# A change to a kernel

A Trainium2 kernel in raw Bass. Each change is traced through the code before it is run; then its result is given, and at the end why.

## The inputs

From the reference program:

~~~python
kernel_name = 'mk_recurrent_d1_jaxref_r4_60df3b'
~~~

The reference program's inputs, by name, type and shape:

~~~text
L0_attn_x: float32 [8, 512, 256]
L0_attn_w_q: float32 [256, 256]
L0_attn_w_k: float32 [256, 256]
L0_attn_w_v: float32 [256, 256]
L0_ffn_wqkv: float32 [2, 256, 1536]
L0_ffn_q_scale: float32 [2, 64]
L0_ffn_k_scale: float32 [2, 64]
L0_ffn_wo: float32 [2, 512, 256]
L0_ffn_ln_g: float32 [2, 256]
L0_ffn_ln_b: float32 [2, 256]
L0_ffn_w1: float32 [2, 256, 1364]
L0_ffn_b1: float32 [2, 1364]
L0_ffn_w2: float32 [2, 682, 256]
L0_ffn_b2: float32 [2, 256]
~~~

## The kernel

This version passes the check below. Parts that the changes do not touch are left out, as marked.

~~~python
from contextlib import ExitStack
import numpy as np
import concourse.bass as bass
from concourse import mybir
ALU = mybir.AluOpType
ACT = mybir.ActivationFunctionType
AX = mybir.AxisListType
F32 = mybir.dt.float32
F32R = mybir.dt.float32r
BF16 = mybir.dt.bfloat16
P = 128
B, N, D = 8, 512, 256
TT = N // P
KD = D // P
HEADS, DH = 8, 64
INNER = HEADS * DH
HID = int(D * 4 * 2 / 3)
# ... lines 18 to 25 left out
XW = 2 * (N + 4)
X1 = N + 4
NLE = "natural_log_exp_and_others"
def ge(engine, sem, value):
    if not isinstance(value, int) or value > 0:
        engine.wait_ge(sem, value)
def at(ap, i):
    return ap[:, bass.ds(i, 1)]
def x_view(xT, b):
    return xT[:, bass.ds(b, 1), 0:2 * X1].rearrange("p b (k c) -> p (b k) c", k=KD)[:, :, 0:N]
def h_view(xT, b):
    return xT[:, bass.ds(b, 1), 0:2 * (X1 - 1)].rearrange("p b (k c) -> p (b k) c", k=KD)[:, :, 0:N]
def spread(ap, n):
    return ap.unsqueeze(2).broadcast_to([ap.shape[0], ap.shape[1], n, ap.shape[2]])
def along(ap, n):
    return ap.unsqueeze(2).broadcast_to([ap.shape[0], ap.shape[1], n])
# ... lines 42 to 47 left out
class Weights:
    def __init__(self, ctx, nc, io):
        def sb(name, shape, dt=F32):
            return ctx.enter_context(nc.sbuf_tensor("w_" + name, shape, dt))
        self.io = io
        self.wq_hi = sb("wq_hi", [P, KD, 3 * INNER], F32R)
        self.wq_lo = sb("wq_lo", [P, KD, 3 * INNER], F32R)
        self.w1_hi = sb("w1_hi", [P, KD, W1T * P], F32R)
        self.w1_lo = sb("w1_lo", [P, KD, W1T * P], F32R)
        self.wo = sb("wo", [P, INNER // P, D])
        self.w2 = sb("w2", [P, HT, D])
# ... lines 59 to 67 left out
        self.S = {n: ctx.enter_context(nc.semaphore("w_" + n)) for n in names}
# ... lines 69 to 71 left out
    def load_w1(self, sp, layer, stage):
        w1 = self.io["w1"][layer].rearrange("(k p) n -> p k n", p=P)
        sp.wait_ge(self.S["w1pad"], layer + 1)
        for s in range(2):
            sp.dma_start(stage[:, :, s * HFULL * P:(s + 1) * HFULL * P], w1[:, :, s * HID:s * HID + HFULL * P]).then_inc(self.S["w1_in"], 16)
            c = 2 * HFULL * P + s * GATE0
            sp.dma_start(stage[:, :, c:c + HREM], w1[:, :, s * HID + HFULL * P:(s + 1) * HID]).then_inc(self.S["w1_in"], 16)
# ... lines 79 to 105 left out
    def high_wqkv(self, act, layer, stage, k):
        act.wait_ge(self.S[f"wq_in{k}"], 16 * (layer + 1))
        act.activation(self.wq_hi[:, k, :], stage[:, k, :], ACT.Copy).then_inc(self.S["wq_hi"], 1)
    def high_w1(self, act, layer, stage, k):
        act.wait_ge(self.S["w1_in"], 64 * (layer + 1))
        act.wait_ge(self.S["small"], self.SMALL)
        act.activation(self.w1_hi[:, k, :], stage[:, k, :], ACT.Copy, scale=self.gcol[:, layer, k:k + 1]).then_inc(self.S["w1_hi"], 1)
    def low_wqkv(self, dve, layer, stage, k):
        dve.wait_ge(self.S["wq_hi"], KD * layer + k + 1)
        dve.tensor_tensor(self.wq_lo[:, k, :], stage[:, k, :], self.wq_hi[:, k, :].bitcast(F32), ALU.subtract).then_inc(self.S["wq_lo"], 1)
    def low_w1(self, dve, layer, stage, k):
        dve.wait_ge(self.S["w1_hi"], KD * layer + k + 1)
        dve.scalar_tensor_tensor(out=self.w1_lo[:, k, :], in0=stage[:, k, :], scalar=self.gcol[:, layer, k:k + 1],
                                 in1=self.w1_hi[:, k, :].bitcast(F32), op0=ALU.mult, op1=ALU.subtract).then_inc(self.S["w1_lo"], 1)
# ... lines 120 to 129 left out
def attention_block(nc, io, W, xT, ident, identb, epsc):
    ctx = ExitStack()
    with ctx:
        def sb(name, shape, dt=F32):
            return ctx.enter_context(nc.sbuf_tensor(name, shape, dt))
        def pb(name):
            return ctx.enter_context(nc.psum_tensor(name, [P, 512], F32))
# ... lines 137 to 146 stand in the diff
        cosT, sinT, x_in = (tables[:, j * TT * D:(j + 1) * TT * D].rearrange("p (t d) -> p t d", t=TT) for j in range(3))
        stage1 = tables[:, 0:KD * W1T * P].rearrange("p (k n) -> p k n", k=KD)
        scl = sb("a_scl", [P, LAYERS, 2, DH])
        scls = sb("a_scls", [P, LAYERS, 2, DH])
        maskT = sb("a_mask", [P, N], BF16)
        stats = sb("a_stats", [P, TT, 6])
        mv = sb("a_mv", [P, TT, 2])
        spare = sb("a_spare", [P, 1])
        lnv = sb("a_lnv", [P, TT])
        rstd = sb("a_rstd", [P, TT])
        xn = sb("a_xn", [P, TT, D])
        hhi = sb("a_hhi", [P, KD, N], F32R)
        hlo = sb("a_hlo", [P, KD, N], F32R)
        raw = sb("a_raw", [P, 2, QKW])
        t2 = sb("a_t2", [P, 2, QKW])
        rot = sb("a_rot", [P, TT, QKW])
        V = sb("a_v", [P, TT, D])
        QK = sb("a_qk", [P, 2 * KD, N])
        Pr = sb("a_p", [P, TT, N])
        PT = sb("a_pt", [P, TT, N])
        mx = sb("a_mx", [P, TT])
        nb = sb("a_nb", [P, TT])
        sums = sb("a_sums", [P, TT])
        rinv = sb("a_rinv", [P, TT])
        O = sb("a_o", [P, TT, D])
        ring = [pb("a_ring0"), pb("a_ring1")]
        psT = pb("a_psT")
# ... lines 174 to 180 stand in the diff
        start_at_zero(nc, S.values())
        block = ctx.enter_context(nc.Block())
        x_v = io["x"].rearrange("b (t p) d -> b p t d", p=P)
        s_v = io["s"].rearrange("b (t p) d -> b p t d", p=P)
        scale = 1.0 / np.sqrt(D)
# ... lines 186 to 194 stand in the diff
            sp.dma_start(x_in[:, :, :], x_v[0]).then_inc(S["x_in0"], 16)
            for j, w in enumerate(("wq", "wk", "wv")):
                sp.dma_start(wraw[:, KD * j:KD * (j + 1), :], io[w].rearrange("(k p) d -> p k d", p=P)).then_inc(S["w_in"], 16)
            sp.dma_start(cosT[:, :, :], io["acos"]).then_inc(S["c_in"], 16)
            sp.dma_start(sinT[:, :, :], io["asin"]).then_inc(S["c_in"], 16)
            sp.dma_start(maskT[:, :], io["amask"]).then_inc(S["c_in"], 16)
            W.load_small(sp, scl, scls)
# ... lines 202 to 224 stand in the diff
            pool.wait_ge(S["c_in"], 48)
            pool.wait_ge(WS["small"], W.SMALL)
            for l in range(LAYERS):
                for tab, s in ((W.cosT, scl), (W.sinT, scls)):
                    rows = tab[:, l].rearrange("p t j d -> p t (j d)")
                    pool.tensor_tensor(rows, rows, s[:, l].rearrange("p j d -> p (j d)").unsqueeze(1).broadcast_to([P, TT, 2 * DH]), ALU.mult).then_inc(WS["tabs"], 1)
            def step(i, front, back):
                if front:
                    for t in range(TT):
                        ge(pool, S["proj_sb"], TILES * i + t + 1)
                        ge(pool, S["rot_done"], TT * i + t - 1)
                        src = raw[:, t % 2, :].rearrange("p (q c s) -> p q c s", q=2, s=2)
                        dst = t2[:, t % 2, :].rearrange("p (q c s) -> p q c s", q=2, s=2)
                        tab = sinT[:, t, :].rearrange("p (c s) -> p c s", s=2).unsqueeze(1).broadcast_to([P, 2, D // 2, 2])
                        pool.tensor_tensor(dst[:, :, :, 0], src[:, :, :, 1], tab[:, :, :, 0], ALU.mult).then_inc(S["t2_done"], 1)
                        pool.tensor_tensor(dst[:, :, :, 1], src[:, :, :, 0], tab[:, :, :, 1], ALU.mult).then_inc(S["t2_done"], 1)
            pipeline(pool, step)
# ... lines 242 to 252 stand in the diff
                if t < TT:
                    ge(act, S["rot_done"], TT * i + t - 1)
                    act.activation(raw[:, t % 2, :], ring[t % 2][:, :], ACT.Copy).then_inc(S["proj_sb"], 1)
                else:
                    act.activation(V[:, t - TT, :], ring[t % 2][:, 0:D], ACT.Copy).then_inc(S["proj_sb"], 1)
            def norm(i):
                ge(act, S["agg"], i + 1)
                act.activation(lnv[:, :], mv[:, :, 1], ACT.Ln, bias=epsc[:, 0:1]).then_inc(S["lnv"], 1)
                ge(act, S["lnv"], i + 1)
# ... lines 262 to 269 stand in the diff
                act.activation(Pr[:, t, 0:w], psS[t % 2][:, 0:w], ACT.Exp, bias=nb[:, t:t + 1], scale=scale,
                               accum_out=sums[:, t:t + 1]).then_inc(S["exp_done"], 1)
            def out(i, t):
                ge(act, S["o_ps"], TT * (i - 1) + t + 1)
                ge(act, S["rinv_done"], TT * (i - 1) + t + 1)
# ... lines 275 to 288 stand in the diff
                if back:
                    softmax(i, 2)
                    out(i, 0)
                if not front:
                    W.high_wqkv(act, 0, stage_q, 1)
                if front:
                    proj(i, 1)
                if back:
                    softmax(i, 3)
                    out(i, 1)
                if front:
                    proj(i, 2)
                if back:
                    out(i, 2)
                if front:
                    proj(i, 3)
                if back:
                    out(i, 3)
                if not front:
# ... lines 308 to 325 stand in the diff
                ge(dve, S["x_in0"], 16 * (i + 1))
                for t in range(TT):
                    dve.bn_stats(stats[:, t, :], x_in[:, t, :]).then_inc(S["bn"], 1)
                ge(dve, S["bn"], TT * (i + 1))
                dve.memset(spare[:, :], 0.0)
                for t in range(TT):
                    last = dve.bn_aggr(mv[:, t, :], stats[:, t, :])
                last.then_inc(S["agg"], 1)
                ge(dve, S["rstd"], i + 1)
                for t in range(TT):
                    last = dve.tensor_scalar(xn[:, t, :], x_in[:, t, :], mv[:, t, 0:1], rstd[:, t:t + 1], ALU.subtract, ALU.mult)
# ... lines 337 to 348 stand in the diff
                tab = cosT[:, t, :].unsqueeze(1).broadcast_to([P, 2, D])
                dve.tensor_tensor(r, raw[:, t % 2, :].rearrange("p (q d) -> p q d", q=2), tab, ALU.mult).then_inc(S["t1_done"], 1)
                ge(dve, S["t1_done"], TT * i + t + 1)
                ge(dve, S["t2_done"], 2 * (TT * i + t + 1))
                dve.tensor_tensor(rot[:, t, :], rot[:, t, :], t2[:, t % 2, :], ALU.add).then_inc(S["rot_done"], 1)
            def maxima(i, t):
# ... lines 355 to 360 left out
                ge(dve, S["exp_done"], TT * (i - 1) + t + 1)
                dve.reciprocal(rinv[:, t:t + 1], sums[:, t:t + 1]).then_inc(S["rinv_done"], 1)
            def p_copy(i, t):
                w = (t + 1) * P
                ge(dve, S["pT_ps"], TT * (i - 1) + t + 1)
# ... lines 366 to 372 stand in the diff
                    dve.wait_ge(S["t2_done"], 2 * TT * B)
                    dve.memset(stage1[:, :, 2 * HFULL * P:], 0.0).then_inc(WS["w1pad"], 1)
                if back:
# ... lines 376 to 384 stand in the diff
                    p_copy(i, 1)
                if front:
                    rotate(i, 0)
                if back:
                    inverse(i, 2)
                    maxima(i, 3)
                    p_copy(i, 2)
                if front:
                    rotate(i, 1)
                if back:
                    inverse(i, 3)
                    p_copy(i, 3)
                if not front:
                    for k in range(KD):
                        W.low_wqkv(dve, 0, stage_q, k)
                    for k in range(KD):
                        W.low_w1(dve, 0, stage1, k)
                    W.b1_columns(dve, 0, psT)
# ... lines 403 to 422 stand in the diff
                for k in range(KD):
                    for t in range(TT):
                        last = pe.transpose(ring[k][:, t * P:(t + 1) * P], xn[:, t, k * P:(k + 1) * P], ident[:, :])
                last.then_inc(S["xT_ps"], 1)
            def project(i, t):
                c0, w = (0, QKW) if t < TT else (QKW, D)
# ... lines 429 to 435 stand in the diff
                for k in range(KD):
                    for a, w_ in ((hhi, whi), (hhi, wlo), (hlo, whi)):
                        last = pe.matmul(ring[t % 2][:, 0:w], a[:, k, tok], w_[:, k, c0:c0 + w], start=(m == 0), stop=(m == 3 * KD - 1))
                        m += 1
# ... lines 440 to 448 stand in the diff
                ge(pe, S["qkT_sb"], TT * i)
                if t >= 2:
                    ge(pe, S["exp_done"], TT * (i - 1) + t - 1)
                pe.matmul(psS[t % 2][:, 0:w], identb[:, :], maskT[:, N - w:N], start=True, stop=False)
                for k in range(KD):
                    last = pe.matmul(psS[t % 2][:, 0:w], QK[:, k, t * P:(t + 1) * P], QK[:, KD + k, 0:w], start=False, stop=(k == KD - 1))
                last.then_inc(S["s_ps"], 1)
            def p_transposes(i, t):
# ... lines 457 to 459 left out
                for k in range(t + 1):
                    last = pe.transpose(psP[t % 2][:, k * P:(k + 1) * P], Pr[:, t, k * P:(k + 1) * P], ident[:, :])
                last.then_inc(S["pT_ps"], 1)
            def values(i, t):
                ge(pe, S["pT_sb"], TT * (i - 1) + t + 1)
                ge(pe, S["proj_sb"], TILES * i)
                if t:
                    ge(pe, S["o_sb"], TT * (i - 1) + t)
                for k in range(t + 1):
# ... lines 469 to 480 stand in the diff
                if back:
                    scores(i, 2)
                    p_transposes(i, 1)
                    values(i, 0)
                if front:
                    project(i, 1)
                if back:
                    scores(i, 3)
                    p_transposes(i, 2)
                    values(i, 1)
                if front:
                    project(i, 2)
                if back:
                    p_transposes(i, 3)
                    values(i, 2)
                if front:
                    project(i, 3)
                if back:
                    values(i, 3)
# ... lines 500 to 509 stand in the diff
    with ctx, stack:
        def sb(name, shape, dt=F32):
            return ctx.enter_context(nc.sbuf_tensor("l_" + name, shape, dt))
        def pb(name, n=1):
            return ctx.enter_context(nc.psum_tensor("l_" + name, [P, 512 * n], F32))
        def sem(name):
            return ctx.enter_context(nc.semaphore("l_" + name))
        QKW = 2 * INNER
        wq_hi, wq_lo, w1_hi, w1_lo, wo, w2 = W.wq_hi, W.wq_lo, W.w1_hi, W.w1_lo, W.wo, W.w2
        b1col, b2col = W.b1col, W.b2col
        cosT, sinT, maskT = W.cosT, W.sinT, W.maskT
        att = sb("att", [P, 2, B * TT * D])
        def part(half, quarter, quarters=1):
            return att[:, half, quarter * 2 * QKW:(quarter + quarters) * 2 * QKW]
        raw = part(0, 0).rearrange("p (a c) -> p a c", a=2)
        Pr = raw
        tmp = part(0, 1).rearrange("p (a c) -> p a c", a=2)
        sq, t2 = tmp[:, 0, :], tmp[:, 1, :]
        OT = tmp[:, :, :].rearrange("p a (b c) -> p (a b) c", c=N)
        rot = part(1, 0, 2).rearrange("p (a c) -> p a c", a=TT)
        PT = rot
# ... lines 531 to 535 left out
        hhi = sb("hhi", [P, KD, N], F32R)
        hlo = sb("hlo", [P, KD, N], F32R)
        ffn_buf = sb("ffn", [P, 6 + HT, N])
        FW = ffn_buf[:, 0:6, :]
        stage1 = FW[:, :, :].rearrange("p a b -> p (a b)")[:, 0:KD * W1T * P].rearrange("p (k n) -> p k n", k=KD)
        dF, sqF, G = FW[:, 0:2, :], FW[:, 2:4, :], FW[:, 4:6, :]
        fhi = sb("fhi", [P, KD, N], F32R)
        flo = sb("flo", [P, KD, N], F32R)
        rstdF = sb("rstdF", [P, N])
        U = ffn_buf[:, 6:6 + HT, :]
        QT = part(1, 2, 2).rearrange("p (a b c) -> p a b c", a=2, b=INNER // P)
        stage = QT[:, :, :, :].rearrange("p a b c -> p (a b c)")[:, 0:KD * 3 * INNER].rearrange("p (k n) -> p k n", k=KD)
        KT = part(0, 2).rearrange("p (b c) -> p b c", b=INNER // P)
        V = part(0, 3).rearrange("p (t c) -> p t c", t=TT)
# ... lines 550 to 553 left out
        ring = [pb("ring0"), pb("ring1")]
        psS = pb("psS", 2)
        psP = pb("psP", 2)
        psF = pb("psF", 2)
        scores_of = (psS, psF)
        down_of = (psP[:, 0:N], psS[:, 0:N])
        hidden_of = ((psF[:, 0:N], psF[:, N:2 * N]), (ring[0][:, :], ring[1][:, :]))
# ... lines 561 to 565 left out
        S = {n: sem(n) for n in names}
        start_at_zero(nc, S.values())
        WS = W.S
        xs = att[:, :, :].rearrange("p j (b t d) -> p j b t d", b=B, t=TT)
# ... lines 570 to 573 left out
        def pipeline(e, step):
            step(0, 0, None)
            with e.Fori(1, B) as i:
                step(i, 0, 0)
            step(B, 1, 0)
            with e.Fori(B + 1, 2 * B) as i:
                step(i, 1, 1)
            step(2 * B, None, 1)
        @block.sync
        def _(sp):
            sp.wait_ge(S["s_ps"], HEADS * B)
            W.load_wqkv(sp, 1, stage)
            sp.wait_ge(S["wo_ps"], B)
            W.load_wo(sp, 1)
            W.load_w1(sp, 1, stage1)
            sp.wait_ge(S["w2_ps"], KD * B)
            W.load_w2(sp, 1)
            sp.wait_ge(S["wo_ps"], LAYERS * B)
            for half in range(2):
                few = slice(half * B // 2, (half + 1) * B // 2)
# ... lines 594 to 596 left out
        def _(pool):
            def rotate(i, t, l):
                ge(pool, S["proj_sb"], 3 * (TT * i + t) + 2)
                ge(pool, S["rot_done"], TT * i + t)
                for j in range(2):
                    src = raw[:, t % 2, j * INNER:(j + 1) * INNER].rearrange("p (h s d) -> p h s d", h=HEADS, s=2)
                    dst = t2[:, j * INNER:(j + 1) * INNER].rearrange("p (h s d) -> p h s d", h=HEADS, s=2)
                    tab = sinT[:, l, t, j, :].rearrange("p (s d) -> p s d", s=2)
                    for s in range(2):
                        pool.tensor_tensor(dst[:, :, s, :], src[:, :, 1 - s, :],
                                           tab[:, s, :].unsqueeze(1).broadcast_to([P, HEADS, DH // 2]), ALU.mult).then_inc(S["t2_done"], 1)
            def scale_k(i, t):
# ... lines 609 to 611 left out
                kr = heads_of(rot[:, t, INNER:QKW], HEADS)
                pool.tensor_tensor(kr, kr, along(rn[:, t, HEADS:2 * HEADS], DH), ALU.mult).then_inc(S["k_scaled"], 1)
            def step(i, la, lf):
                attn, ffn = la is not None, lf is not None
                turn = attn and ffn and la != lf
                def normalize():
                    ge(pool, S["rstdF_done"], i)
                    pool.tensor_tensor(dF, dF, rstdF[:, :].unsqueeze(1).broadcast_to([P, KD, N]), ALU.mult).then_inc(S["hn_done"], 1)
                if ffn and la != lf:
                    normalize()
                    pool.wait_ge(S["hn_done"], i)
                if attn and la != lf:
                    ge(pool, WS["wq_lo"], KD * (la + 1))
                    pool.memset(QT[DH:P, 0, :, :], 0.0)
                    pool.memset(QT[0:DH, 1, :, :], 0.0).then_inc(S["zeroed"], 1)
                    pool.wait_ge(S["zeroed"], la + 1)
                if attn:
                    for t in range(2):
                        rotate(i, t, la)
                        scale_k(i, t)
                if ffn and la == lf:
                    normalize()
                if attn:
                    rotate(i, 2, la)
                    scale_k(i, 2)
                if ffn:
                    ge(pool, S["f_hi"], i)
                    pool.tensor_tensor(flo[:, :, :], dF, fhi[:, :, :].bitcast(F32), ALU.subtract).then_inc(S["f_lo"], 1)
                if attn:
                    rotate(i, 3, la)
                    scale_k(i, 3)
                    for h in range(HEADS):
                        ge(pool, S["rinv_done"], HEADS * i + h + 1)
                        pr = Pr[:, h % 2, :].rearrange("p (t c) -> p t c", t=TT)
                        pool.tensor_tensor(pr[:, 0, P:2 * P], pr[:, 0, P:2 * P], rinv[:, h % 2, 0:1].broadcast_to([P, P]), ALU.mult)
                        pool.tensor_tensor(pr[:, 1:TT, :], pr[:, 1:TT, :], along(rinv[:, h % 2, 1:TT], 2 * P), ALU.mult).then_inc(S["p_done"], 1)
            pipeline(pool, step)
        @block.scalar
        def _(act):
            act.preload_act_table_set(NLE)
            def copies(i, t):
                for c in range(3):
# ... lines 654 to 657 left out
                    dst = raw[:, t % 2, c * INNER:(c + 1) * INNER] if c < 2 else V[:, t, :]
                    act.activation(dst, ring[(t + c) % 2][:, :], ACT.Copy).then_inc(S["proj_sb"], 1)
# ... lines 660 to 667 left out
            def high(b, n):
                ge(act, S["proj_ps"], 3 * TT * (n - 1))
                act.activation(hhi[:, :, :], h_view(xT, b), ACT.Copy).then_inc(S["h_hi"], 1)
            def q_evac(i, t):
                ge(act, S["qT_ps"], TT * i + t + 1)
                for par in range(2):
                    rows = slice(par * DH, (par + 1) * DH)
                    last = act.activation(QT[rows, par, :, t * P:(t + 1) * P], psS[rows, 0:512].rearrange("p (a c) -> p a c", c=P), ACT.Copy)
# ... lines 676 to 687 left out
            def p_evac(i, h):
                ge(act, S["pT_ps"], HEADS * i + h + 1)
                act.activation(PT[:, h % 2, 0:512], psP[:, 0:512], ACT.Copy).then_inc(S["pT_sb0"], 1)
# ... lines 691 to 699 left out
            def step(i, la, lf):
# ... lines 701 to 705 left out
                def inverse_deviation():
                    ge(act, S["var_ps"], i)
                    act.activation(rstdF[:, :], psF[:, N:2 * N], ACT.Ln, bias=epsc[:, 0:1]).then_inc(S["lnF_done"], 1)
# ... lines 709 to 713 left out
                if turn:
                    act.wait_ge(S["proj_ps"], 3 * TT * B)
                    for k in range(KD):
                        W.high_wqkv(act, 1, stage, k)
# ... lines 718 to 728 left out
                if ffn:
                    ge(act, S["hn_done"], i)
                    act.activation(fhi[:, :, :], dF, ACT.Copy).then_inc(S["f_hi"], 1)
# ... lines 732 to 742 left out
                if attn:
                    act.preload_act_table_set(NLE)
                    high((i + 1) % B, i + 2)
                    for h in range(HEADS + 3):
# ... lines 747 to 750 left out
                        if turn and 4 <= h < 4 + KD:
                            act.wait_ge(S["w1_ps"], HT * B)
                            W.high_w1(act, 1, stage1, h - 4)
                        if h >= 3 and h % 2 == 0:
                            pair = (h - 3) // 2
                            ge(act, S["o_ps"], HEADS // 2 * i + pair + 1)
                            act.activation(OT[:, pair, :], ring[pair % 2][:, :], ACT.Copy).then_inc(S["o_sb"], 1)
            high(0, 1)
            pipeline(act, step)
        @block.vector
        def _(dve):
            dve.memset(U[:, HFULL, :], 0.0)
            def rotate(i, t, l):
# ... lines 764 to 768 left out
                for j in range(2):
                    last = dve.tensor_tensor(heads_of(rot[:, t, j * INNER:(j + 1) * INNER], HEADS),
                                             heads_of(raw[:, t % 2, j * INNER:(j + 1) * INNER], HEADS),
                                             cosT[:, l, t, j, :].unsqueeze(1).broadcast_to([P, HEADS, DH]), ALU.mult)
# ... lines 773 to 775 left out
                dve.tensor_tensor(rot[:, t, :], rot[:, t, :], t2, ALU.add).then_inc(S["rot_done"], 1)
# ... lines 777 to 786 left out
            def low(b, n):
                ge(dve, S["h_hi"], n)
                dve.tensor_tensor(hlo[:, :, :], h_view(xT, b), hhi[:, :, :].bitcast(F32), ALU.subtract).then_inc(S["h_lo"], 1)
            def add_ffn(i, c, l):
                ge(dve, S["w2_ps"], KD * (i - 1) + c + 1)
                xk = xT[:, bass.ds(i - 1 - B * l, 1), c * X1:c * X1 + N]
                dve.scalar_tensor_tensor(out=xk, in0=down_of[c].unsqueeze(1), scalar=b2col[:, l, c:c + 1], in1=xk,
# ... lines 794 to 797 left out
            def step(i, la, lf):
                attn, ffn = la is not None, lf is not None
                turn = attn and ffn and la != lf
                def less_mean():
                    ge(dve, S["mean_ps"], i)
                    for k in range(KD):
                        last = dve.tensor_tensor(dF[:, k], dF[:, k], psF[:, 0:N], ALU.subtract)
# ... lines 805 to 807 left out
                if turn:
                    for k in range(KD):
                        W.low_wqkv(dve, 1, stage, k)
# ... lines 811 to 831 left out
                if turn:
                    ge(dve, S["u_done"], HT * i)
                    dve.memset(stage1[:, :, 2 * HFULL * P:], 0.0).then_inc(WS["w1pad"], 1)
                if attn:
                    low((i + 1) % B, i + 2)
                if not attn:
                    add_ffn(i, 0, lf)
                else:
                    ge(dve, S["sc_done"], i + 1)
                    for h in range(HEADS + 2):
# ... lines 842 to 849 left out
                        if h >= 2:
                            ge(dve, S["pT_ps"], HEADS * i + h - 1)
                            dve.tensor_copy(PT[:, h % 2, 512:896], psP[:, 512:896]).then_inc(S["pT_sb1"], 1)
# ... lines 853 to 857 left out
                        if turn and 4 <= h < 4 + KD:
                            W.low_w1(dve, 1, stage1, h - 4)
                if ffn:
                    add_ffn(i, 1, lf)
                if attn:
                    ge(dve, S["wo_ps"], i + 1)
                    for k in range(KD):
                        xk = xT[:, bass.ds(i - B * la, 1), k * X1:k * X1 + N]
                        dve.tensor_tensor(xk, xk, psP[:, k * N:(k + 1) * N].unsqueeze(1), ALU.add).then_inc(S["x_attn"], 1)
                    if turn:
                        W.b1_columns(dve, 1, psF)
                    ge(dve, S["x_attn"], KD * (i + 1))
                    dve.tensor_scalar(dF, h_view(xT, i - B * la), 1.0, None, ALU.mult).then_inc(S["h_ready"], 1)
            low(0, 1)
            pipeline(dve, step)
        @block.tensor
        def _(pe):
            def project(i, t):
                for c in range(3):
                    n = 3 * (TT * i + t) + c
                    if t == 0 and c == 0:
                        ge(pe, S["h_lo"], i + 1)
                    elif t or c > 1:
                        ge(pe, S["proj_sb"], n - 1)
                    m = 0
                    for k in range(KD):
                        for a, w in ((hhi, wq_hi), (hhi, wq_lo), (hlo, wq_hi)):
                            last = pe.matmul(ring[(t + c) % 2][:, :], a[:, k, t * P:(t + 1) * P], w[:, k, c * INNER:(c + 1) * INNER],
                                             start=(m == 0), stop=(m == 3 * KD - 1))
                            m += 1
                    last.then_inc(S["proj_ps"], 1)
            def mean(i):
                ge(pe, S["h_ready"], i)
                for k in range(KD):
                    last = pe.matmul(psF[:, 0:N], ones[:, :], dF[:, k], start=(k == 0), stop=(k == KD - 1))
                last.then_inc(S["mean_ps"], 1)
            def variance(i):
                ge(pe, S["sqF_done"], i)
                for k in range(KD):
                    last = pe.matmul(psF[:, N:2 * N], ones[:, :], sqF[:, k, :], start=(k == 0), stop=(k == KD - 1))
# ... lines 898 to 920 left out
            def transposes(i, t):
                n = TT * i + t
                for j, (there, free, done) in enumerate((("rot_done", "qT_sb", "qT_ps"), ("k_scaled", "kT_sb", "kT_ps"))):
# ... lines 924 to 926 left out
                    for a in range(INNER // P):
                        last = pe.transpose(psS[:, j * 512 + a * P:j * 512 + (a + 1) * P],
                                            rot[:, t, j * INNER + a * P:j * INNER + (a + 1) * P], ident[:, :])
# ... lines 930 to 942 left out
            def p_transposes(i, h, ffn):
# ... lines 944 to 949 left out
                for t in range(TT):
                    last = pe.transpose(psP[:, t * 2 * P:t * 2 * P + P], Pr[:, h % 2, t * 2 * P + P:(t + 1) * 2 * P], ident[:, :])
                    if t:
                        last = pe.transpose(psP[:, (t - 1) * 2 * P + P:t * 2 * P], Pr[:, h % 2, t * 2 * P:t * 2 * P + P], ident[:, :])
                last.then_inc(S["pT_ps"], 1)
            def values(i, h):
                pair, rows = h // 2, slice(h % 2 * DH, (h % 2 + 1) * DH)
# ... lines 957 to 962 left out
                for t in range(TT):
                    w = 2 * P if t < TT - 1 else P
                    last = pe.matmul(ring[pair % 2][rows, t * P:t * P + w], V[:, t, h * DH:(h + 1) * DH], PT[:, h % 2, t * 2 * P:t * 2 * P + w],
# ... lines 966 to 968 left out
            def output(i):
                for a in range(INNER // P):
                    ge(pe, S["o_sb"], HEADS // 2 * i + a + 1)
                    for c in range(KD):
                        last = pe.matmul(psP[:, c * N:(c + 1) * N], wo[:, a, c * P:(c + 1) * P], OT[:, a, :],
                                         start=(a == 0), stop=(a == INNER // P - 1))
                last.then_inc(S["wo_ps"], 1)
            def step(i, la, lf):
# ... lines 977 to 983 left out
                if attn:
                    project(i, 0)
                if ffn and la == lf:
                    mean(i)
                if attn:
                    project(i, 1)
# ... lines 990 to 992 left out
                if attn:
                    project(i, 2)
                    transposes(i, 1)
                    project(i, 3)
# ... lines 997 to 1011 left out
                if attn:
# ... lines 1013 to 1027 left out
                    if turn:
                        ge(pe, S["exp_done"], HEADS * (i + 1))
                        W.b1_products(pe, 1, stage1, psF)
# ... lines 1031 to 1038 left out
            pipeline(pe, step)
        stack.close()
        combine_block(nc, io, xT, ident, xs, xs_in, ffn_buf, (psS, psP))
def combine_block(nc, io, xT, ident, xs, xs_in, buffers, banks):
    ctx = ExitStack()
    with ctx:
# ... lines 1045 to 1050 left out
        S = {n: ctx.enter_context(nc.semaphore("c_" + n)) for n in names}
# ... lines 1052 to 1054 left out
        def pairs(e, body):
            for par in range(2):
                body(0, par)
            with e.Fori(1, B // 2) as i:
# ... lines 1059 to 1061 left out
        def _(sp):
            def store(i, par):
                b = 2 * i + par
                ge(sp, S["sum"], b + 1)
                sp.dma_start(o_v[bass.ds(b, 1)].rearrange("b p t d -> p b t d"), x_in[:, bass.ds(b, 1)]).then_inc(S["out"], 16)
            pairs(sp, store)
            sp.wait_ge(S["out"], 16 * B)
        @block.gpsimd
        def _(pool):
            for half in range(2):
                pool.wait_ge(xs_in[half], 32)
            def body(i, par):
# ... lines 1074 to 1076 left out
                pool.tensor_tensor(Q[:, par].unsqueeze(1), E[:, par].unsqueeze(1), s_in[:, bass.ds(b, 1)], ALU.mult).then_inc(S["prod"], 1)
# ... lines 1078 to 1087 left out
        def _(dve):
            def copy(i, par):
                b = 2 * i + par
                ge(dve, S["tr"], b - 1)
                dve.tensor_scalar(yT[:, par], x_view(xT, b), 1.0, None, ALU.mult).then_inc(S["yT"], 1)
            def add_x(i, par):
                b = 2 * i + par
                ge(dve, S["prod"], b + 1)
                xb = x_in[:, bass.ds(b, 1)]
                dve.tensor_tensor(xb, Q[:, par].unsqueeze(1), xb, ALU.add).then_inc(S["sum"], 1)
# ... lines 1098 to 1101 left out
            with dve.Fori(1, B // 2) as i:
# ... lines 1103 to 1105 left out
            for par in range(2):
                add_x(B // 2 - 1, par)
        @block.tensor
        def _(pe):
            def body(i, par):
# ... lines 1111 to 1113 left out
                for t in range(TT):
                    for k in range(KD):
                        last = pe.transpose(ps[par][:, t, k * P:(k + 1) * P], yT[:, par, k, t * P:(t + 1) * P], ident[:, :])
                last.then_inc(S["tr"], 1)
            pairs(pe, body)
def build(nc, io):
    with ExitStack() as ctx:
        xT = ctx.enter_context(nc.sbuf_tensor("xT", [P, B, XW], F32))
        ident = ctx.enter_context(nc.sbuf_tensor("ident", [P, P], F32))
# ... lines 1123 to 1127 left out
        with nc.Block() as block:
            @block.sync
            def _(sp):
                sp.dma_start(ident[:, :], io["ident"]).then_inc(id_in, 16)
                sp.wait_ge(id_in, 16)
            @block.vector
            def _(dve):
                dve.memset(ones[:, :], 1.0 / D)
                dve.memset(epsc[:, :], EPS)
                dve.memset(xT[:, :, X1 - 1], 0.0)
                dve.wait_ge(id_in, 16)
                dve.tensor_copy(identb[:, :], ident[:, :]).then_inc(id_bf, 1)
                dve.wait_ge(id_bf, 1)
        W = Weights(ctx, nc, io)
        attention_block(nc, io, W, xT, ident, identb, epsc)
        layers_block(nc, io, W, xT, ident, identb, ones, epsc)
# ... lines 1144 to 1175 left out
def kernel(**inputs):
# ... lines 1177 to 1185 left out
    for key, a in arrays.items():
        io[key[3:]] = nc.dram_tensor(key, a.shape, mybir.dt.from_np(a.dtype), kind="ExternalInput").ap()
    io["s"] = nc.dram_tensor("scratch_s", (B, N, D), F32, kind="Internal").ap()
    io["out"] = nc.dram_tensor("out_dram", (B, N, D), F32, kind="ExternalOutput").ap()
# ... lines 1190 to 1192 left out
~~~

## The check

Each version is built for the chip and then run in the instruction-level simulator with its race detector on. The run must end, and the outputs must be finite and agree with the reference within bounds. A version can fail by a data race, a semaphore race, a deadlock, NaN or inf, wrong values, a read of memory that it has not written, or a refusal by the build. The simulator fills memory that was never written with NaN and refuses most reads of bytes that still belong to an earlier tile.

## Change 1, to the kernel above

~~~diff
--- before.py
+++ after.py
@@ -137,10 +137,8 @@
         def sem(name):
             return ctx.enter_context(nc.semaphore("a_" + name))
         QKW = 2 * D
-        wboth = sb("aw_stage", [P, 2 * KD * 3 * D])
-        wst = wboth[:, 0:KD * 3 * D].rearrange("p (k n) -> p k n", k=KD)
-        wraw = wboth[:, KD * 3 * D:].rearrange("p (k n) -> p k n", k=3 * KD)
-        stage_q = wboth[:, 0:KD * 3 * INNER].rearrange("p (k n) -> p k n", k=KD)
+        stage_q = sb("aw_stage", [P, KD, 3 * INNER])
+        wraw = stage_q[:, 0, :].rearrange("p (k n) -> p k n", k=3 * KD)
         whi = sb("aw_hi", [P, KD, 3 * D], F32R)
         wlo = sb("aw_lo", [P, KD, 3 * D], F32R)
         tables = sb("a_tables", [P, 3 * TT * D])
@@ -174,7 +172,9 @@
         psS = [pb("a_psS0"), pb("a_psS1")]
         psP = [pb("a_psP0"), pb("a_psP1")]
         psO = pb("a_psO")
-        names = ("w_in c_in w_tr w_ev w_hi w_lo x_in0 bn agg lnv rstd xn xT_ps xT_hi xT_sb xT_lo "
+        w_bank = (ring[0], ring[1], psT)
+        qkT_bank = (psT, psP[0])
+        names = ("w_in c_in w_tr w_hi w_lo x_in0 bn agg lnv rstd xn xT_ps xT_hi xT_sb xT_lo "
                  "proj_ps proj_sb t2_done t1_done rot_done qkT_ps qkT_sb s_ps m_red m_bias exp_done "
                  "rinv_done pT_ps pT_sb o_ps o_sb out_dma").split()
         S = {n: sem(n) for n in names}
@@ -186,9 +186,12 @@
         TILES = 2 * TT
         def pipeline(e, step):
             step(0, True, False)
-            with e.Fori(1, B) as i:
+            with e.Fori(1, B - 1) as i:
                 step(i, True, True)
+            step(B - 1, True, True)
             step(B, False, True)
+        def has_next(i, front):
+            return front and not (isinstance(i, int) and i == B - 1)
         WS = W.S
         @block.sync
         def _(sp):
@@ -202,23 +205,18 @@
             W.load_wo(sp, 0)
             sp.wait_ge(WS["w2pad"], 1)
             W.load_w2(sp, 0)
-            sp.wait_ge(S["w_hi"], 1)
-            sp.wait_ge(S["w_lo"], 1)
             sp.wait_ge(S["w_tr"], 3)
             W.load_wqkv(sp, 0, stage_q)
             def step(i, front, back):
-                if front and not (isinstance(i, int) and i == B - 1):
+                if has_next(i, front):
                     ge(sp, S["xn"], i + 1)
                     sp.dma_start(at(x_in[:, :, :].unsqueeze(1), 0), x_v[bass.ds(i + 1, 1)].rearrange("b p t d -> p b t d")).then_inc(S["x_in0"], 16)
                 if back:
                     ge(sp, S["o_sb"], TT * i)
                     sp.dma_start(s_v[bass.ds(i - 1, 1)].rearrange("b p t d -> p b t d"), O[:, :, :].unsqueeze(1)).then_inc(S["out_dma"], 16)
-            step(0, True, False)
-            with sp.Fori(1, B - 1) as i:
-                step(i, True, True)
-            step(B - 1, False, True)
-            W.load_w1(sp, 0, stage1)
-            step(B, False, True)
+                if isinstance(i, int) and i == B - 1:
+                    W.load_w1(sp, 0, stage1)
+            pipeline(sp, step)
             sp.wait_ge(S["out_dma"], 16 * (B + 1))
         @block.gpsimd
         def _(pool):
@@ -242,11 +240,6 @@
         @block.scalar
         def _(act):
             act.preload_act_table_set(NLE)
-            for j in range(3 * KD // 2):
-                act.wait_ge(S["w_tr"], j + 1)
-                act.activation(wst[:, 0:KD, j * D:(j + 1) * D], ring[j % 2][:, :].rearrange("p (k o) -> p k o", k=KD), ACT.Copy).then_inc(S["w_ev"], 1)
-            act.wait_ge(S["w_ev"], 3)
-            act.activation(whi[:, :, :], wst[:, :, :], ACT.Copy).then_inc(S["w_hi"], 1)
             def proj(i, t):
                 n = TILES * i + t
                 ge(act, S["proj_ps"], n + 1)
@@ -262,8 +255,10 @@
                 act.activation(rstd[:, :], lnv[:, :], ACT.Exp, scale=-0.5).then_inc(S["rstd"], 1)
             def high(i):
                 ge(act, S["xT_ps"], i + 1)
-                for k in range(KD):
+                for k in (1, 0):
                     act.activation(hhi[:, k, :], ring[k][:, :], ACT.Copy).then_inc(S["xT_hi"], 1)
+                ge(act, S["xT_lo"], KD * i + 1)
+                act.activation(xT[:, bass.ds(i, 1), X1:X1 + N], ring[1][:, :].unsqueeze(1), ACT.Copy).then_inc(S["xT_sb"], 1)
             def softmax(i, t):
                 w = (t + 1) * P
                 ge(act, S["m_bias"], TT * (i - 1) + t + 1)
@@ -275,14 +270,16 @@
                 if t == 0:
                     ge(act, S["out_dma"], 16 * i)
                 act.activation(O[:, t, :], psO[:, 0:D], ACT.Copy, scale=rinv[:, t:t + 1]).then_inc(S["o_sb"], 1)
+            def qk_evac(i, t):
+                ge(act, S["qkT_ps"], TT * i + t + 1)
+                act.activation(QK[:, :, t * P:(t + 1) * P], qkT_bank[t % 2][:, :].rearrange("p (a c) -> p a c", c=P), ACT.Copy).then_inc(S["qkT_sb"], 1)
             def step(i, front, back):
                 if front:
-                    norm(i)
+                    high(i)
                 if back:
                     softmax(i, 0)
                     softmax(i, 1)
                 if front:
-                    high(i)
                     proj(i, 0)
                 if not front:
                     W.high_wqkv(act, 0, stage_q, 0)
@@ -308,18 +305,25 @@
                     for k in range(KD):
                         W.high_w1(act, 0, stage1, k)
                 if front:
-                    for t in range(TT):
-                        ge(act, S["qkT_ps"], TT * i + t + 1)
-                        act.activation(QK[:, :, t * P:(t + 1) * P], psT[:, :].rearrange("p (a c) -> p a c", c=P), ACT.Copy).then_inc(S["qkT_sb"], 1)
-                    for t in range(TT, 2 * TT):
-                        proj(i, t)
+                    qk_evac(i, 0)
+                    qk_evac(i, 1)
+                    proj(i, TT)
+                    qk_evac(i, 2)
+                    proj(i, TT + 1)
+                    if has_next(i, front):
+                        norm(i + 1)
+                    qk_evac(i, 3)
+                    proj(i, TT + 2)
+                    proj(i, TT + 3)
+            norm(0)
+            for j in range(3):
+                act.wait_ge(S["w_tr"], j + 1)
+                act.activation(whi[:, :, j * D:(j + 1) * D], w_bank[j][:, :].rearrange("p (k o) -> p k o", k=KD), ACT.Copy).then_inc(S["w_hi"], 1)
             pipeline(act, step)
         @block.vector
         def _(dve):
             dve.memset(W.b1raw[:, :, :], 0.0).then_inc(WS["b1pad"], 1)
             dve.memset(W.w2[:, HFULL, :], 0.0).then_inc(WS["w2pad"], 1)
-            dve.wait_ge(S["w_hi"], 1)
-            dve.tensor_tensor(wlo[:, :, :], wst[:, :, :], whi[:, :, :].bitcast(F32), ALU.subtract).then_inc(S["w_lo"], 1)
             dve.memset(spare[:, :], 0.0).then_inc(S["out_dma"], 16)
             dve.wait_ge(S["c_in"], 48)
             def norm(i):
@@ -337,12 +341,10 @@
                 last.then_inc(S["xn"], 1)
             def low(i):
                 ge(dve, S["xT_ps"], i + 1)
-                ge(dve, S["xT_hi"], KD * (i + 1))
-                for k in range(KD):
+                for k in (1, 0):
+                    ge(dve, S["xT_hi"], KD * i + KD - k)
                     dve.tensor_tensor(hlo[:, k, :], ring[k][:, :], hhi[:, k, :].bitcast(F32), ALU.subtract).then_inc(S["xT_lo"], 1)
-                for k in range(KD):
-                    last = dve.tensor_copy(xT[:, bass.ds(i, 1), k * X1:k * X1 + N], ring[k][:, :].unsqueeze(1))
-                last.then_inc(S["xT_sb"], 1)
+                dve.tensor_copy(xT[:, bass.ds(i, 1), 0:N], ring[0][:, :].unsqueeze(1)).then_inc(S["xT_sb"], 1)
             def rotate(i, t):
                 ge(dve, S["proj_sb"], TILES * i + t + 1)
                 r = rot[:, t, :].rearrange("p (q d) -> p q d", q=2)
@@ -366,7 +368,7 @@
                 dve.tensor_copy(PT[:, t, 0:w], psP[t % 2][:, 0:w]).then_inc(S["pT_sb"], 1)
             def step(i, front, back):
                 if front:
-                    norm(i)
+                    low(i)
                 else:
                     dve.wait_ge(S["rot_done"], TT * B)
                     dve.wait_ge(S["xn"], B)
@@ -376,9 +378,6 @@
                     maxima(i, 0)
                     maxima(i, 1)
                     inverse(i, 0)
-                if front:
-                    low(i)
-                if back:
                     p_copy(i, 0)
                     inverse(i, 1)
                     maxima(i, 2)
@@ -403,20 +402,24 @@
                 if front:
                     rotate(i, 2)
                     rotate(i, 3)
+                    if has_next(i, front):
+                        norm(i + 1)
+            norm(0)
+            for j in range(3):
+                dve.wait_ge(S["w_hi"], j + 1)
+                part = slice(j * D, (j + 1) * D)
+                dve.tensor_tensor(wlo[:, :, part], w_bank[j][:, :].rearrange("p (k o) -> p k o", k=KD), whi[:, :, part].bitcast(F32), ALU.subtract).then_inc(S["w_lo"], 1)
             pipeline(dve, step)
         @block.tensor
         def _(pe):
             pe.wait_ge(S["w_in"], 48)
             for j in range(3):
-                if j >= 2:
-                    pe.wait_ge(S["w_ev"], j - 1)
                 for k in range(KD):
                     for o in range(KD):
-                        last = pe.transpose(ring[j % 2][:, k * D + o * P:k * D + (o + 1) * P],
+                        last = pe.transpose(w_bank[j][:, k * D + o * P:k * D + (o + 1) * P],
                                             wraw[:, KD * j + o, k * P:(k + 1) * P], ident[:, :])
                 last.then_inc(S["w_tr"], 1)
-            pe.wait_ge(S["w_ev"], 3)
-            pe.wait_ge(S["w_lo"], 1)
+            pe.wait_ge(S["w_lo"], 3)
             def x_transposes(i):
                 ge(pe, S["xn"], i + 1)
                 ge(pe, S["proj_sb"], TILES * i)
@@ -429,7 +432,7 @@
                 tok = slice((t % TT) * P, (t % TT + 1) * P)
                 if t < 2:
                     ge(pe, S["xT_lo"], KD * (i + 1))
-                    ge(pe, S["xT_sb"], i + 1)
+                    ge(pe, S["xT_sb"], KD * (i + 1))
                 else:
                     ge(pe, S["proj_sb"], TILES * i + t - 1)
                 m = 0
@@ -440,9 +443,10 @@
                 last.then_inc(S["proj_ps"], 1)
             def qk_transposes(i, t):
                 ge(pe, S["rot_done"], TT * i + t + 1)
-                ge(pe, S["qkT_sb"], TT * i + t)
+                if t >= 2:
+                    ge(pe, S["qkT_sb"], TT * i + t - 1)
                 for a in range(2 * KD):
-                    last = pe.transpose(psT[:, a * P:(a + 1) * P], rot[:, t, a * P:(a + 1) * P], ident[:, :])
+                    last = pe.transpose(qkT_bank[t % 2][:, a * P:(a + 1) * P], rot[:, t, a * P:(a + 1) * P], ident[:, :])
                 last.then_inc(S["qkT_ps"], 1)
             def scores(i, t):
                 w = (t + 1) * P
@@ -469,12 +473,11 @@
                     last = pe.matmul(psO[:, 0:D], PT[:, t, k * P:(k + 1) * P], V[:, k, :], start=(k == 0), stop=(k == t))
                 last.then_inc(S["o_ps"], 1)
             def step(i, front, back):
+                if front:
+                    x_transposes(i)
                 if back:
                     scores(i, 0)
                     scores(i, 1)
-                if front:
-                    x_transposes(i)
-                if back:
                     p_transposes(i, 0)
                 if front:
                     project(i, 0)
@@ -500,10 +503,14 @@
                 if not front:
                     W.b1_products(pe, 0, stage1, psT)
                 if front:
-                    for t in range(TT):
-                        qk_transposes(i, t)
-                    for t in range(TT, 2 * TT):
-                        project(i, t)
+                    qk_transposes(i, 0)
+                    qk_transposes(i, 1)
+                    project(i, TT)
+                    qk_transposes(i, 2)
+                    project(i, TT + 1)
+                    qk_transposes(i, 3)
+                    project(i, TT + 2)
+                    project(i, TT + 3)
             pipeline(pe, step)
 def layers_block(nc, io, W, xT, ident, identb, ones, epsc):
     ctx, stack = ExitStack(), ExitStack()
~~~

### Trace

1. The diff, hunk by hunk.
- Staging: `stage_q` becomes the tensor `[P, KD, 3*INNER]`. `wraw` is its k=0 half and `wst` goes.
- Names: `w_bank` = ring0, ring1, psT; `qkT_bank` = psT, psP[0]; semaphore `w_ev` goes.
- `pipeline` peels trip B-1; `has_next` is added.
- sync: the `w_hi`/`w_lo` waits go, `pipeline` is used, and `load_w1` sits at i == B-1.
- scalar: the weight evacuation moves; `high` runs k=1 then 0 and copies ring1 to xT; `qk_evac` is added; `norm(i+1)` is early.
- vector: per-bank `wlo`; `low` interleaved with `high` and first in the step; `norm(i+1)` last.
- tensor: three weight banks, `xT_sb` at KD*(i+1), `x_transposes` first, `qk_transposes` interleaved with the V projections.

2. Staging. `stage_q` holds 2*1536 = 3072 floats, as `wboth` did (2*2*3*256 = 3072). `wraw` has 1536 = 6*256, so the split into 3*KD rows fits. Does `load_wqkv` overwrite `wraw` too early? The sync engine still has `sp.wait_ge(S["w_tr"], 3)`. Each increment rides on the last transpose of a group, and TensorE completes in program order, so every read of `wraw` is over. The removed `w_hi`/`w_lo` waits guarded `wst`, which no longer exists.

3. Weight split. PE fills ring0, ring1 and psT without waiting; each is fresh. ScalarE reads bank j after `w_tr` j+1, VectorE after `w_hi` j+1. While VectorE reads bank 0, ScalarE may read bank 1 and PE write bank 2: three different banks. Next writers of these banks are `x_transposes(0)` and `qk_transposes(0,0)`, both behind `pe.wait_ge(S["w_lo"], 3)`. That value also implies `w_hi` 3, so `whi` and `wlo` are complete for `project`. VectorE takes one PSUM input and one SBUF input, which is legal. Every printed use of `w_ev` is removed.

4. Start-up order. VectorE runs `norm(0)` before `wlo`, ScalarE `norm(0)` before `whi`. VectorE waits for `rstd` 1, ScalarE for `agg` 1, which VectorE raises first. PE needs only `w_in` 48 for `w_tr`. x[0], `w_in` and `c_in` loads are all issued ahead of sync's wait for `w_tr`, and `w2pad` is raised before VectorE's first wait. No cycle forms.

5. `high`/`low`, trip 0. ScalarE: hhi[1] from ring1 (`xT_hi`=1), hhi[0] from ring0 (=2), then wait `xT_lo` >= 1. VectorE: k=1 waits `KD*i + KD - k` = 1 and reads ring1 while ScalarE may be on ring0; k=0 waits 2, so ScalarE has left ring0. ScalarE's copy of ring1 starts after hlo[1] finished and overlaps VectorE on ring0 only. No bank is shared.

6. `xT_sb` gets one increment from each of two engines. Can trip i's wait be met by other increments? At i=0 PE waits for 2, the whole total then possible. Increment 3 needs `xT_ps` 2, which PE raises only after the wait passed. At i=3 it is 8 of 8, by the same argument. The copies land at columns 0:512 and 516:1028, as `k*X1` gave before. `project(i,0)` and `project(i,1)` both wait, so neither ring is overwritten early.

7. WAR on hhi/hlo: `project(i-1,7)` reads them last. `high(i)` and `low(i)` wait on `xT_ps` i+1, and PE issues `x_transposes(i)` after that projection and after `proj_sb` 8*i. Ordered. The same wait frees `rot` (read by `qk_transposes(i-1,3)`) for `rotate(i,0)`.

8. Early `norm(i+1)`. It rewrites `xn`, read by `x_transposes(i)`; VectorE's `low(i)` earlier waited `xT_ps` i+1. `mv` and `rstd`: VectorE passed `rstd` i+1 before, and ScalarE passed `xT_ps` i+1, which follows `xn` i+1. x_in: sync loads x[i+1] after `xn` i+1, and `norm(i+1)` waits 16*(i+2). Last loop trip i=6 normalises 7 at `x_in0` 128; trip 7 skips it by `has_next`. Sync skips its load likewise, so 8 loads match 8 norms.

9. qk banks. psP[0] is also the target of `p_transposes` 0 and 2. Does `qk_transposes(i,1)` write it while `p_copy(i,2)` still reads? PE ran `values(i,2)` earlier, behind `pT_sb` TT*(i-1)+3, so the copy is complete. Next, `p_transposes(i+1,0)` against `qk_evac(i,3)`: PE already passed `ge(pe, S["qkT_sb"], TT * i)` in `scores(i+1,0)`, value 4*(i+1). Inside a trip t=2 waits 4i+1 (psT free), t=3 waits 4i+2 (psP[0] free). For t=0, psT was last read by `qk_evac(i-1,2)`, covered by that same scores wait; in trip 0 by `w_lo`. `p_copy(i,3)` reads psP[1], another bank.

10. Deadlock in the tail of a middle trip. PE: qk0, qk1, project4, qk2, project5, qk3, project6, project7. ScalarE: evac0, evac1, proj4, evac2, proj5, norm, evac3, proj6, proj7. project4 needs `proj_sb` 8i+3; project6 needs 8i+5, proj4, ahead of evac2. qk3 needs evac1 and rotate3; rotate3 needs proj3 and Pool. ScalarE's norm needs VectorE's aggregation after rotate3, whose inputs are all earlier. Every wait points backwards.

11. Other displaced guards. psO at `values(i,0)` has no `o_sb` wait; `proj_sb` 8*i covers it, since proj7 follows `out(i-1,3)` on ScalarE's FIFO. V is rewritten by proj4 only after project4, which PE completes after `values(i,3)`. QK is rewritten after qk0, behind `scores(i,3)`.

12. Sync tail. Trip 7 stores after `o_sb` 28, then `load_w1` waits `w1pad`, raised by VectorE in step 8 after `rot_done` 32, `xn` 8 and `t2_done` 64. `out(8,0)` needs `out_dma` 128: 16 from the memset plus seven stores. Reached. The bodies of `load_wqkv` and `maxima` are left out; nothing printed depends on a change there.

13. Weighing. No fault is found. The riskiest new access is psP[0] as a qk bank, closed by `ge(pe, S["qkT_sb"], TT * i)` one way and the `pT_sb` wait in `values` the other. Next is the shared `xT_sb` count, closed by the full-total wait. The forecast is a pass.

Verdict before the run: it passes the check (chance of passing: 88 in 100).

### Result

The version passed the check.

## Why change 1 passed

A near version failed with a data race:

~~~text
PsumBankConflict: PSUM bank conflict (core 0): DVE READ(a_ring1) and the earlier Activation READ(a_ring1) both use PSUM bank 1, partitions 0-31, and nothing orders them: the earlier instruction is Activation instruction #8 and engine DVE is only synchronized with Activation instructions through #7.
Prior Instruction I-303 : ACT Activation out=[dt.float32@xT_set+516:[[8256, 128], [1, 512]]] in=[dt.float32@a_ring1_set:[[512, 128], [1, 512]], 0, 1, 0] func=ActivationFunctionType.Copy  update:S[a_xT_sb]++1
[cut]
~~~

From that version to this one:

~~~diff
--- before.py
+++ after.py
@@ -256,6 +256,7 @@
             def high(i):
                 ge(act, S["xT_ps"], i + 1)
-                for k in range(KD):
+                for k in (1, 0):
                     act.activation(hhi[:, k, :], ring[k][:, :], ACT.Copy).then_inc(S["xT_hi"], 1)
+                ge(act, S["xT_lo"], KD * i + 1)
                 act.activation(xT[:, bass.ds(i, 1), X1:X1 + N], ring[1][:, :].unsqueeze(1), ACT.Copy).then_inc(S["xT_sb"], 1)
             def softmax(i, t):
@@ -341,6 +342,6 @@
             def low(i):
                 ge(dve, S["xT_ps"], i + 1)
-                ge(dve, S["xT_hi"], KD * (i + 1))
-                for k in range(KD):
+                for k in (1, 0):
+                    ge(dve, S["xT_hi"], KD * i + KD - k)
                     dve.tensor_tensor(hlo[:, k, :], ring[k][:, :], hhi[:, k, :].bitcast(F32), ALU.subtract).then_inc(S["xT_lo"], 1)
                 dve.tensor_copy(xT[:, bass.ds(i, 1), 0:N], ring[0][:, :].unsqueeze(1)).then_inc(S["xT_sb"], 1)
~~~

The easiest place to break is `ring[1]`, which has three readers on two engines. ScalarE takes `hhi[1]` from it, VectorE takes `hlo[1]`, and ScalarE now also copies it to `xT`, a job VectorE did before.

The near version ran k=0 then k=1 on both engines and issued the `xT` copy with no wait on VectorE. On ScalarE, VectorE waited only `ge(dve, S["xT_hi"], KD * (i + 1))`, which ends at ScalarE's second `hhi` copy. The message names this pair: a DVE read of `a_ring1` and I-303, the Copy to `xT_set+516` that raises `a_xT_sb`. DVE was synchronized through Activation #7, and the copy is #8.

Here `ge(act, S["xT_lo"], KD * i + 1)` holds that copy until one `hlo` is done. Taking `(1, 0)` on both engines makes that one `hlo[1]`. VectorE is then left with ring0, and `ge(dve, S["xT_hi"], KD * i + KD - k)` keeps it off ring0 until ScalarE's `hhi[0]` copy is done.

The deciding rule, that two unordered reads of one bank and quadrant by different engines conflict, is in the message. The Trainium skill's page on PSUM says the same of ScalarE and VectorE reads. This version on a chip: not run.

The trace in hindsight. The forecast was right. Step 5 decided it: it followed the k=1, k=0 order and the `xT_lo` wait, and found ring0 and ring1 never shared. That covers the pair on which the near version failed, VectorE's read of ring1 and ScalarE's copy of ring1 to `xT`. The pass agrees with step 6 on the two-engine `xT_sb` count, with step 9 on psP[0], and with step 10 on the absence of a deadlock in that run. Step 12 states that the bodies of `load_wqkv` and `maxima` are left out; step 2 leans on `load_wqkv` only for what it writes into `stage_q`.

To carry over. When a PSUM evacuation moves to another engine, list every reader of that bank on both engines and find the wait that orders each pair, reads against reads included. Check too that the loop order makes the counted increment the access that matters.
